# A change to a kernel

A Trainium2 kernel in Tile. Each change is traced through the code before it is run; then its result is given, and at the end why.

## The kernel

This version passes the check below. Lines that stand in the diff are not repeated here, as marked.

~~~python
from contextlib import ExitStack
import concourse.bass as bass
import concourse.tile as tile
from concourse import mybir
# ... lines 5 to 10 stand in the diff
AF = mybir.ActivationFunctionType
# ... lines 12 to 17 stand in the diff
EPS = 1e-05
@with_exitstack
def tile_decoder_layer(
    ctx: ExitStack,
    tc: tile.TileContext,
    x: bass.AP,
    enc: bass.AP,
    mask: bass.AP,
    Wq: bass.AP,
    bq: bass.AP,
    Wk: bass.AP,
    bk: bass.AP,
    Wv: bass.AP,
    bv: bass.AP,
    Wo: bass.AP,
    bo: bass.AP,
    W_cross: bass.AP,
    shift_weights: bass.AP,
    gate: bass.AP,
    xWq: bass.AP,
    xWk: bass.AP,
    xWv: bass.AP,
    xWo: bass.AP,
    w_gate: bass.AP,
    w_up: bass.AP,
    w_down: bass.AP,
    out: bass.AP,
):
    nc = tc.nc
    B, S, D = x.shape
    S2 = enc.shape[1]
    H = gate.shape[0]
    HD = D // H
    MS = shift_weights.shape[1]
# ... lines 52 to 65 stand in the diff
    ps = ctx.enter_context(tc.tile_pool(name="ps", bufs=2, space=PSUM))
    def pair():
        return pp.tile([P, 2, CH], F32, tag="pair", name="pair")
    def single():
# ... lines 70 to 120 stand in the diff
            nc.sync.dma_start(
                xt[:, n * QT : (n + 1) * QT, :],
                x[b, n * CH : (n + 1) * CH, :].rearrange("(t p) d -> p t d", p=P),
            )
        return xt
    x_next = load_x(0)
    stage_cm = tc.tile_pool(name="stage", bufs=1)
    stage = stage_cm.__enter__()
    def rows_in(src, n, dt, tag, eng):
        t = stage.tile([P, n, src.shape[1]], dt, tag=tag, name=tag)
        eng.dma_start(t, src.rearrange("(n p) f -> p n f", p=P))
        return t
    wq_n = rows_in(Wq, NC, F32, "wq_n", nc.sync)
    wk_n = rows_in(Wk, NC, F32, "wk_n", nc.scalar)
    wv_n = rows_in(Wv, NC, F32, "wv_n", nc.sync)
    wo_n = rows_in(Wo, NC, F32, "wo_n", nc.scalar)
    gt = stage.tile([P, NC], F32, name="gt")
# ... lines 138 to 147 stand in the diff
                gt[:, c : c + 1],
                gate[hs].unsqueeze(1).unsqueeze(2).to_broadcast([HPC, HD, 1]),
            )
            nc.sync.dma_start(
# ... lines 152 to 168 stand in the diff
            tz = stage.tile([P, HD, MS], F32, tag="tz", name="tz", bufs=2)
            nc.vector.tensor_copy(tz, sw[:, c, :].unsqueeze(1).to_broadcast([P, HD, MS]))
            nc.gpsimd.affine_select(
                out=tz, in_=tz, compare_op=ALU.is_equal, fill=0.0, base=-HD * h,
                pattern=[[-1, HD], [1, MS]], channel_multiplier=1,
            )
            nc.vector.tensor_reduce(mm[:, h, :], tz, AX.X, ALU.add)
        nc.vector.tensor_scalar(mm, mm, g1[:, c : c + 1], None, ALU.mult)
        wg_ = stage.tile([P, HD], F32, tag="wg_", name="wg_", bufs=2)
        nc.vector.tensor_scalar(wg_, wc[:, c, :], gs[:, c : c + 1], None, ALU.mult)
        nc.vector.tensor_tensor(
# ... lines 180 to 214 stand in the diff
            for i in range(n):
                nc.tensor.transpose(
# ... lines 217 to 249 stand in the diff
                nc.tensor.transpose(
                    t[:, b * S2 : (b + 1) * S2],
                    en[:, b, c * P : (c + 1) * P],
# ... lines 253 to 285 stand in the diff
        for i in range(QT):
            nc.vector.bn_stats(st[:, i, :], xt[:, n * QT + i, :])
            nc.vector.bn_aggr(mv[:, i, :], st[:, i, :])
        ve = small.tile([P, QT], F32, tag="ve", name="ve")
        nc.vector.tensor_scalar(ve, mv[:, :, 1], EPS, None, ALU.add)
        rs = small.tile([P, QT], F32, tag="rs", name="rs")
        nc.gpsimd.tensor_tensor(rs, ve, mhalf[:, :QT], ALU.pow)
        t = pair()
        for i in range(QT):
            xn = wk3.tile([P, D], F32, tag="xn", name="xn")
            nc.vector.tensor_scalar(
                xn, xt[:, n * QT + i, :], mv[:, i, 0:1], rs[:, i : i + 1],
                ALU.subtract, ALU.mult,
            )
            for c in range(NC):
# ... lines 301 to 324 stand in the diff
            for c in range(NC):
# ... lines 326 to 332 stand in the diff
            for c in range(NC):
                nc.tensor.matmul(
                    t[:, i, :], aT[:, c, i * P : (i + 1) * P], w[:, c, :],
                    start=(c == 0), stop=(c == NC - 1),
# ... lines 337 to 493 stand in the diff
                for k in range(2):
                    nc.vector.copy_predicated(
                        sc[:, k], mk[:, n * QT + i, :].unsqueeze(1).to_broadcast([P, 4, S2]),
                        neg_c.unsqueeze(2).to_broadcast([P, 4, S2]),
# ... lines 498 to 504 stand in the diff
                nc.scalar.activation(pr, pr, AF.Exp)
                t = pair().rearrange("p a (j q) -> p a j q", q=P)
# ... lines 507 to 527 stand in the diff
                    nc.tensor.matmul(
# ... lines 529 to 541 stand in the diff
        nc.vector.tensor_tensor(xs, t, xs, ALU.add)
        nc.sync.dma_start(
            out[b, n * CH : (n + 1) * CH, :].rearrange("(t p) d -> p t d", p=P), xs
        )
    for b in range(B):
        xt = x_next
        mk = xpool.tile([P, NT, S2], U8, tag="mk", name=f"mk{b}")
# ... lines 549 to 562 stand in the diff
            ffn(b, xt, n)
_INS = [
    "x", "ctx_1024", "mask_BxSxS2_bk1",
    "L0_attn_Wq", "L0_attn_bq", "L0_attn_Wk", "L0_attn_bk", "L0_attn_Wv", "L0_attn_bv",
    "L0_attn_Wo", "L0_attn_bo", "L0_attn_W_cross", "L0_attn_shift_weights", "L0_attn_gate",
    "L0_xattn_Wq", "L0_xattn_Wk", "L0_xattn_Wv", "L0_xattn_Wo",
    "L0_ffn_w_gate", "L0_ffn_w_up", "L0_ffn_w_down",
]
_OUT = ((4, 1024, 256), "float32")
def kernel(**inputs):
    import numpy as _np
    import concourse.bacc as _bacc
    import concourse.tile as _tile
    from concourse import mybir as _mybir
    from concourse.bass_utils import run_bass_kernel_spmd as _run
    nc = _bacc.Bacc("TRN2", target_bir_lowering=False, num_devices=1)
    arrays, args = {}, []
    for name in _INS:
        a = _np.ascontiguousarray(inputs[name])
        arrays[f"in_{name}_dram"] = a
        args.append(nc.dram_tensor(f"in_{name}_dram", a.shape, _mybir.dt.from_np(a.dtype), kind="ExternalInput").ap())
    shape, dtype = _OUT
    args.append(nc.dram_tensor("out_dram", shape, _mybir.dt.from_np(_np.dtype(dtype)), kind="ExternalOutput").ap())
    with _tile.TileContext(nc) as tc:
        tile_decoder_layer(tc, *args)
    r = _run(nc, [arrays], core_ids=[0])
    return r.results[0]["out_dram"]
~~~

## The check

Each version is built for the chip and then run in the instruction-level simulator with its race detector on. The run must end, and the outputs must be finite and agree with the reference within bounds. A version can fail by a data race, a semaphore race, a deadlock, NaN or inf, wrong values, a read of memory that it has not written, or a refusal by the build. The simulator fills memory that was never written with NaN and refuses most reads of bytes that still belong to an earlier tile. Tile gives a tile its slot at its first write; tiles of one tag take their slots in the order in which the code first writes them, while other ready work may be reordered; a deadlock over slots is found when the kernel is built.

## Change 1, to the kernel above

~~~diff
--- before.py
+++ after.py
@@ -5,6 +5,7 @@
 from concourse.masks import make_identity
 from concourse._compat import with_exitstack
 F32 = mybir.dt.float32
+F32R = mybir.dt.float32r
 BF16 = mybir.dt.bfloat16
 I32 = mybir.dt.int32
 U8 = mybir.dt.uint8
@@ -12,6 +13,7 @@
 ALU = mybir.AluOpType
 AX = mybir.AxisListType
 PSUM = bass.MemoryType.PSUM
+ENG = mybir.EngineType
 P = 128
 CAUSAL = -1.0e30
 NEG = -1000000000.0
@@ -52,14 +54,17 @@
     HID = w_gate.shape[0]
     NC = D // P
     NG = H // 4
+    NHP = H // 2
     NT = S // P
     CH = 512
     NQ = S // CH
     QT = CH // P
     NH = HID // P
     HPC = P // HD
+    NA = HPC // 2
     SCALE = HD ** (-0.5)
     W = 32
+    V1 = HD + 1
     SB = B * S2
     const = ctx.enter_context(tc.tile_pool(name="const", bufs=1))
     pp = ctx.enter_context(tc.tile_pool(name="pp", bufs=3, space=PSUM))
@@ -70,51 +75,78 @@
         return ps.tile([P, CH], F32, tag="single", name="single")
     ident = const.tile([P, P], F32, name="ident")
     make_identity(nc, ident)
-    ident_b = const.tile([P, P], BF16, name="ident_b")
-    nc.vector.tensor_copy(ident_b, ident)
-    mask_qk = const.tile([P, P], BF16, name="mask_qk")
-    mask_kq = const.tile([P, P], BF16, name="mask_kq")
-    for m, cm, st in ((mask_qk, 1, -1), (mask_kq, -1, 1)):
-        nc.gpsimd.memset(m, 0.0)
-        nc.gpsimd.affine_select(
-            out=m, in_=m, compare_op=ALU.is_ge, fill=CAUSAL, base=0,
-            pattern=[[st, P]], channel_multiplier=cm,
-        )
+    perm = const.tile([P, P], F32, name="perm")
+    nc.vector.tensor_copy(
+        perm.rearrange("p (j f a) -> p j f a", j=2, f=HD),
+        ident.rearrange("p (a j f) -> p j f a", j=2, f=HD),
+    )
+    id2 = const.tile([P, 2, P], BF16, name="id2")
+    cm_qk = const.tile([P, 2, P], BF16, name="cm_qk")
+    cm_kq = const.tile([P, 2, P], BF16, name="cm_kq")
+    for half in range(2):
+        for r in range(2):
+            rows = slice(64 * r, 64 * r + 64)
+            nc.gpsimd.memset(id2[rows, half], 1.0)
+            nc.gpsimd.affine_select(
+                out=id2[rows, half], in_=id2[rows, half], compare_op=ALU.is_equal,
+                fill=0.0, base=64 * half, pattern=[[-1, P]], channel_multiplier=1,
+            )
+            for m, sgn in ((cm_qk, 1), (cm_kq, -1)):
+                nc.gpsimd.memset(m[rows, half], 0.0)
+                nc.gpsimd.affine_select(
+                    out=m[rows, half], in_=m[rows, half], compare_op=ALU.is_ge,
+                    fill=CAUSAL, base=64 * half * sgn, pattern=[[-sgn, P]],
+                    channel_multiplier=sgn,
+                )
     neg_c = const.tile([P, 1], F32, name="neg_c")
     nc.vector.memset(neg_c, NEG)
     mhalf = const.tile([P, NT], F32, name="mhalf")
     nc.vector.memset(mhalf, -0.5)
-    NMP = 2
-    mpads = []
-    for i in range(NMP):
-        m = const.tile([P, QT, P], F32, name=f"mpad{i}")
-        nc.gpsimd.memset(m, 0.0)
-        mpads.append(m)
+    blk = const.tile([P, HPC], F32, name="blk")
+    nc.gpsimd.memset(blk, 1.0)
+    for sgn, base in ((1, 0), (-1, HD - 1)):
+        nc.gpsimd.affine_select(
+            out=blk, in_=blk, compare_op=ALU.is_ge, fill=0.0, base=base,
+            pattern=[[-HD * sgn, HPC]], channel_multiplier=sgn,
+        )
+    mpad = const.tile([P, QT, P], F32, name="mpad")
+    nc.gpsimd.memset(mpad, 0.0)
+    odd = const.tile([P, 1], F32, name="odd")
+    nc.gpsimd.memset(odd, 0.0)
+    sel_f = const.tile([P, 2, P], F32, name="sel_f")
+    nc.gpsimd.memset(sel_f, 0.0)
+    for p in range(2):
+        for j in range(2):
+            for d, v in ((0, 1.0), (1, -1.0)):
+                nc.gpsimd.affine_select(
+                    out=sel_f[:, p], in_=sel_f[:, p], compare_op=ALU.not_equal, fill=v,
+                    base=-(64 * j + 2 * p + d), pattern=[[0, P]], channel_multiplier=1,
+                )
+            nc.gpsimd.affine_select(
+                out=odd, in_=odd, compare_op=ALU.not_equal, fill=1.0,
+                base=-(64 * j + 2 * p + 1), pattern=[[0, 1]], channel_multiplier=1,
+            )
+    sel = const.tile([P, 2, P], F32R, name="sel")
+    nc.vector.tensor_copy(sel, sel_f)
     bo_b = const.tile([P, D], F32, name="bo_b")
     nc.scalar.dma_start(bo_b, bo.partition_broadcast(P))
     bv_b = const.tile([P, D], F32, name="bv_b")
     nc.scalar.dma_start(bv_b, bv.partition_broadcast(P))
-    bqp = const.tile([P, NG], F32, name="bqp")
-    bkp = const.tile([P, NG], F32, name="bkp")
-    wqT = const.tile([P, NC, NG * P], F32, name="wqT")
-    wkT = const.tile([P, NC, NG * P], F32, name="wkT")
+    bqp = const.tile([P, NC], F32, name="bqp")
+    bkp = const.tile([P, NC], F32, name="bkp")
+    wqT = const.tile([P, NC, D], F32, name="wqT")
+    wkT = const.tile([P, NC, D], F32, name="wkT")
     wvT = const.tile([P, NC, D], F32, name="wvT")
     woT = const.tile([P, NC, D], F32, name="woT")
-    xwq = const.tile([P, NC, NG * P], F32, name="xwq")
+    xwq = const.tile([P, NC, D], F32, name="xwq")
     xwo = const.tile([P, NC, D], F32, name="xwo")
-    k2T = const.tile([P, NG, SB], F32, name="k2T")
-    k2d = const.tile([P, NG, 4, S2], F32, name="k2d")
-    nc.gpsimd.memset(k2d, 0.0)
-    v2 = const.tile([S2, B, H, W], F32, name="v2")
+    k2T = const.tile([P, NC, SB], F32, name="k2T")
+    k2d = const.tile([P, NC, HPC, S2], F32, name="k2d")
+    v2 = const.tile([S2, B, H * V1 + W - V1], F32, name="v2")
     wgT = const.tile([P, NC, HID], F32, name="wgT")
     wuT = const.tile([P, NC, HID], F32, name="wuT")
     wdT = const.tile([P, NH, D], F32, name="wdT")
     xpool = ctx.enter_context(tc.tile_pool(name="xpool", bufs=2))
-    big = ctx.enter_context(tc.tile_pool(name="big", bufs=1))
-    qpool = ctx.enter_context(tc.tile_pool(name="qpool", bufs=2))
-    wk2 = ctx.enter_context(tc.tile_pool(name="wk2", bufs=2))
-    wk3 = ctx.enter_context(tc.tile_pool(name="wk3", bufs=3))
-    small = ctx.enter_context(tc.tile_pool(name="small", bufs=4))
     def load_x(b):
         xt = xpool.tile([P, NT, D], F32, tag="x", name=f"x{b}")
         for n in range(NQ):
@@ -138,10 +170,11 @@
     sw = stage.tile([P, NC, MS], F32, name="sw")
     wc = stage.tile([P, NC, HD], F32, name="wc")
     bqn = stage.tile([P, NC], F32, name="bqn")
-    nc.vector.memset(bkp, 1.0)
+    bkn = stage.tile([P, NC], F32, name="bkn")
     nc.scalar.dma_start(wc, W_cross.rearrange("(c h) f g -> (h f) c g", c=NC))
     with nc.allow_non_contiguous_dma(reason="small vectors, once"):
         nc.scalar.dma_start(bqn, bq.rearrange("(c p) -> p c", p=P))
+        nc.sync.dma_start(bkn, bk.rearrange("(c p) -> p c", p=P))
         for c in range(NC):
             hs = slice(c * HPC, (c + 1) * HPC)
             nc.scalar.dma_start(
@@ -152,17 +185,11 @@
                 sw[:, c, :],
                 shift_weights[hs].unsqueeze(1).to_broadcast([HPC, HD, MS]),
             )
-        for j in range(4):
-            nc.sync.dma_start(
-                bkp[W * j : W * j + HD, :],
-                bk.rearrange("(g j f) -> j f g", j=4, f=HD)[j],
-            )
     gs = stage.tile([P, NC], F32, name="gs")
     nc.scalar.activation(gs, gt, AF.Sigmoid)
     g1 = stage.tile([P, NC], F32, name="g1")
     nc.vector.tensor_scalar(g1, gs, -1.0, 1.0, ALU.mult, ALU.add)
-    bd = stage.tile([P, NC, HPC, W], F32, name="bd")
-    nc.vector.memset(bd, 0.0)
+    bd = stage.tile([P, NC, P], F32, name="bd")
     for c in range(NC):
         mm = stage.tile([P, HPC, HD], F32, tag="mm", name="mm", bufs=2)
         for h in range(HPC):
@@ -180,35 +207,32 @@
             mm, mm, wg_.unsqueeze(1).to_broadcast([P, HPC, HD]), ALU.add
         )
         nc.vector.tensor_scalar(mm, mm, SCALE, None, ALU.mult)
-        nc.gpsimd.affine_select(
-            out=mm, in_=mm, compare_op=ALU.is_ge, fill=0.0, base=0,
-            pattern=[[-HD, HPC], [0, HD]], channel_multiplier=1,
+        nc.vector.tensor_tensor(
+            mm, mm, blk.unsqueeze(2).to_broadcast([P, HPC, HD]), ALU.mult
         )
-        nc.gpsimd.affine_select(
-            out=mm, in_=mm, compare_op=ALU.is_ge, fill=0.0, base=HD - 1,
-            pattern=[[HD, HPC], [0, HD]], channel_multiplier=-1,
+        nc.vector.tensor_copy(
+            bd[:, c, :].rearrange("p (j f a) -> p j f a", j=2, f=HD),
+            mm.rearrange("p (a j) f -> p j f a", j=2),
         )
-        nc.vector.tensor_copy(bd[:, c, :, 0:HD], mm)
-    bdf = bd.rearrange("p c h w -> p c (h w)")
-    HW = HPC * W
     for ec in range(NC):
         t = single()
         for c in range(NC):
             nc.tensor.matmul(
-                t[:, c * HW : (c + 1) * HW],
+                t[:, c * P : (c + 1) * P],
                 wq_n[:, c, ec * P : (ec + 1) * P],
-                bdf[:, c, :],
+                bd[:, c, :],
                 start=True, stop=True,
             )
-        nc.vector.tensor_copy(wqT[:, ec, :], t)
+        nc.vector.tensor_copy(wqT[:, ec, :], t[:, :D])
     t = single()
-    for g in range(NG):
-        c, o = divmod(g * P, HW)
+    for c in range(NC):
         nc.tensor.matmul(
-            t[:, g : g + 1], bdf[:, c, o : o + P], bqn[:, c : c + 1],
-            start=True, stop=True,
+            t[:, c : c + 1], bd[:, c, :], bqn[:, c : c + 1], start=True, stop=True
         )
-    nc.vector.tensor_copy(bqp, t[:, 0:NG])
+    nc.vector.tensor_copy(bqp, t[:, :NC])
+    t = single()
+    nc.tensor.matmul(t[:, :NC], perm, bkn, start=True, stop=True)
+    nc.vector.tensor_copy(bkp, t[:, :NC])
     def transposed(src, n, put):
         for fc in range(src.shape[2] // P):
             t = pair().rearrange("p a b -> p (a b)")
@@ -217,33 +241,36 @@
                     t[:, i * P : (i + 1) * P], src[:, i, fc * P : (fc + 1) * P], ident
                 )
             put(fc, t[:, : n * P])
-    nc.vector.memset(wkT, 0.0)
-    transposed(
-        wk_n, NC,
-        lambda fc, t: nc.vector.tensor_copy(
-            wkT[:, fc, :].rearrange("p (h w) -> p h w", w=W)[:, :, 0:HD],
-            t.rearrange("p (h w) -> p h w", w=HD),
-        ),
-    )
+    def put_k(fc, t):
+        for c in range(NC):
+            nc.vector.tensor_copy(
+                wkT[:, fc, c * P : (c + 1) * P].rearrange("p (j f a) -> p j f a", j=2, f=HD),
+                t[:, c * P : (c + 1) * P].rearrange("p (a j f) -> p j f a", j=2, f=HD),
+            )
+    transposed(wk_n, NC, put_k)
     transposed(wv_n, NC, lambda fc, t: nc.vector.tensor_copy(wvT[:, fc, :], t))
     transposed(wo_n, NC, lambda fc, t: nc.vector.tensor_copy(woT[:, fc, :], t))
     stage_cm.__exit__(None, None, None)
-    def late_weights(late):
-        raw = late.tile([P, 3, NC, D], F32, tag="raw", name="raw")
-        for k, w in enumerate((xWq, xWk, xWv)):
-            nc.sync.dma_start(raw[:, k], w.rearrange("(n p) f -> p n f", p=P))
+    qk = ctx.enter_context(tc.tile_pool(name="qk", bufs=2))
+    w4 = ctx.enter_context(tc.tile_pool(name="w4", bufs=4))
+    wes = ctx.enter_context(tc.tile_pool(name="wes", bufs=5))
+    wk2 = ctx.enter_context(tc.tile_pool(name="wk2", bufs=2))
+    wk3 = ctx.enter_context(tc.tile_pool(name="wk3", bufs=3))
+    small = ctx.enter_context(tc.tile_pool(name="small", bufs=4))
+    def wide(shape, name, dt=F32):
+        return w4.tile(shape, dt, tag="w4", name=name)
+    def late_weights():
+        raw = []
+        for k, w in enumerate((xWk, xWv)):
+            r = wide([P, NC, D], "raw")
+            nc.sync.dma_start(r, w.rearrange("(n p) f -> p n f", p=P))
+            raw.append(r)
+        nc.sync.dma_start(xwq, xWq.rearrange("(n p) f -> p n f", p=P))
         nc.sync.dma_start(xwo, xWo.rearrange("(n p) f -> p n f", p=P))
-        en = wk2.tile([P, QT, D], F32, tag="nat", name="en")[:S2, :B, :]
+        en = wes.tile([P, 2, CH], F32, tag="es", name="en").rearrange("p a b -> p (a b)")
+        en = en.rearrange("p (b d) -> p b d", d=D)[:S2, :B, :]
         nc.sync.dma_start(en, enc.rearrange("b s d -> s b d"))
-        xwk = late.tile([P, NC, NG * P], F32, tag="raw", name="xwk")
-        for dst, k in ((xwq, 0), (xwk, 1)):
-            nc.gpsimd.memset(dst, 0.0)
-            for c in range(NC):
-                nc.gpsimd.tensor_copy(
-                    dst[:, c, :].rearrange("p (h w) -> p h w", w=W)[:, :, 0:HD],
-                    raw[:, k, c, :].rearrange("p (h w) -> p h w", w=HD),
-                )
-        enT = wk2.tile([P, NC, CH], F32, tag="aT", name="enT")[:, :, :SB]
+        enT = wes.tile([P, 2, CH], F32, tag="es", name="enT")[:, :, :SB]
         for c in range(NC):
             t = single()
             for b in range(B):
@@ -253,33 +280,42 @@
                     ident[:S2, :S2],
                 )
             nc.vector.tensor_copy(enT[:, c, :], t[:, :SB])
-        for g in range(NG):
+        for k in range(NC):
             t = single()
             for c in range(NC):
                 nc.tensor.matmul(
-                    t[:, :SB], xwk[:, c, g * P : (g + 1) * P], enT[:, c, :],
+                    t[:, :SB], raw[0][:, c, k * P : (k + 1) * P], enT[:, c, :],
                     start=(c == 0), stop=(c == NC - 1),
                 )
-            nc.vector.tensor_copy(k2T[:, g, :], t[:, :SB])
+            nc.vector.tensor_copy(k2T[:, k, :], t[:, :SB])
         nc.gpsimd.memset(v2, 1.0)
         for b in range(B):
             t = single()
             for c in range(NC):
                 nc.tensor.matmul(
-                    t[:S2, :D], enT[:, c, b * S2 : (b + 1) * S2], raw[:, 2, c, :],
+                    t[:S2, :D], enT[:, c, b * S2 : (b + 1) * S2], raw[1][:, c, :],
                     start=(c == 0), stop=(c == NC - 1),
                 )
             nc.vector.tensor_copy(
-                v2[:, b, :, 0:HD], t[:S2, :D].rearrange("p (h w) -> p h w", w=HD)
-            )
-        for w, wT, n in ((w_gate, wgT, NH), (w_up, wuT, NH), (w_down, wdT, NC)):
-            wi = late.tile([P, n, w.shape[1]], I32, tag="raw", name="wi")
-            nc.sync.dma_start(wi, w.rearrange("(n p) f -> p n f", p=P))
-            wf = late.tile([P, n, w.shape[1]], F32, tag="raw", name="wf")
-            nc.vector.tensor_scalar(wf, wi, 1.0 / 127.0, None, ALU.mult)
-            transposed(
-                wf, n, lambda fc, t, wT=wT: nc.vector.tensor_copy(wT[:, fc, :], t)
-            )
+                v2[:, b, : H * V1].rearrange("p (h w) -> p h w", w=V1)[:, :, 0:HD],
+                t[:S2, :D].rearrange("p (h w) -> p h w", w=HD),
+            )
+        for w, wT in ((w_gate, wgT), (w_up, wuT), (w_down, wdT)):
+            n_all, f = w.shape[0] // P, w.shape[1]
+            step = max(1, 1024 // f)
+            for n0 in range(0, n_all, step):
+                n = min(step, n_all - n0)
+                rows = w[n0 * P : (n0 + n) * P, :].rearrange("(n p) f -> p n f", p=P)
+                wi = wide([P, n, f], "wi", I32)
+                nc.sync.dma_start(wi, rows)
+                wf = wide([P, n, f], "wf")
+                nc.vector.tensor_scalar(wf, wi, 1.0 / 127.0, None, ALU.mult)
+                transposed(
+                    wf, n,
+                    lambda fc, t, wT=wT, n0=n0, n=n: nc.vector.tensor_copy(
+                        wT[:, fc, n0 * P : (n0 + n) * P], t
+                    ),
+                )
     def layer_norm_T(xt, n):
         st = small.tile([P, QT, nc.vector.BN_STATS_DIM], F32, tag="st", name="st")
         mv = small.tile([P, QT, nc.vector.BN_AGGR_DIM], F32, tag="mv", name="mv")
@@ -301,24 +337,30 @@
                 nc.tensor.transpose(
                     t[:, c, i * P : (i + 1) * P], xn[:, c * P : (c + 1) * P], ident
                 )
-        xnT = wk2.tile([P, NC, CH], F32, tag="xnT", name="xnT")
+        xnT = wide([P, NC, CH], "xnT")
         nc.scalar.copy(xnT, t)
         return xnT
-    def normalise(acc, nat, g):
+    def normalise(acc):
         aS = wk2.tile([P, CH], F32, tag="aS", name="aS")
         nc.vector.tensor_copy(aS, acc)
-        t = single()
-        for i in range(QT):
-            nc.tensor.transpose(t[:, i * P : (i + 1) * P], aS[:, i * P : (i + 1) * P], ident)
-        tv = t.rearrange("p (i j w) -> p i j w", j=4, w=W)
-        rd = small.tile([P, QT, 4], F32, tag="rd", name="rd")
-        nc.vector.reciprocal(rd, tv[:, :, :, HD])
-        nc.vector.tensor_tensor(
-            nat[:, :, g * 4 * HD : (g + 1) * 4 * HD].rearrange("p i (j w) -> p i j w", w=HD),
-            tv[:, :, :, 0:HD],
-            rd.unsqueeze(3).to_broadcast([P, QT, 4, HD]),
-            ALU.mult,
-        )
+        def rest(nat, g):
+            t = single()
+            for i in range(QT):
+                nc.tensor.transpose(
+                    t[:, i * P : (i + 1) * P], aS[:, i * P : (i + 1) * P], ident
+                )
+            tv = t.rearrange("p (i j w) -> p i j w", j=4, w=W)
+            rd = small.tile([P, QT, 4], F32, tag="rd", name="rd")
+            nc.vector.reciprocal(rd, tv[:, :, :, HD])
+            nc.vector.tensor_tensor(
+                nat[:, :, g * 4 * HD : (g + 1) * 4 * HD].rearrange(
+                    "p i (j w) -> p i j w", w=HD
+                ),
+                tv[:, :, :, 0:HD],
+                rd.unsqueeze(3).to_broadcast([P, QT, 4, HD]),
+                ALU.mult,
+            )
+        return rest
     def out_proj(nat, w, xt, n):
         t = pair()
         for i in range(QT):
@@ -326,7 +368,7 @@
                 nc.tensor.transpose(
                     t[:, c, i * P : (i + 1) * P], nat[:, i, c * P : (c + 1) * P], ident
                 )
-        aT = wk2.tile([P, NC, CH], F32, tag="aT", name="aT")
+        aT = wide([P, NC, CH], "aT")
         nc.scalar.copy(aT, t)
         t = pair().rearrange("p a (i d) -> p (a i) d", d=D)
         for i in range(QT):
@@ -337,157 +379,210 @@
                 )
         xs = xt[:, n * QT : (n + 1) * QT, :]
         nc.vector.tensor_tensor(xs, t, xs, ALU.add)
-    turn = [0]
-    def self_attention(xt):
-        kTs = big.tile([P, NG, S], F32, tag="kT", name="kT")
-        vs = big.tile([P, NT, H, W], F32, tag="vs", name="vs")
-        nc.gpsimd.memset(vs[:, :, :, HD:W], 1.0)
-        def project(n):
-            xnT = layer_norm_T(xt, n)
-            qT = qpool.tile([P, NG, CH], F32, tag="qT", name="qT")
-            for g in range(NG):
-                t = pair()
-                for k, w in enumerate((wqT, wkT)):
-                    for c in range(NC):
-                        nc.tensor.matmul(
-                            t[:, k, :], w[:, c, g * P : (g + 1) * P], xnT[:, c, :],
-                            start=(c == 0), stop=(c == NC - 1),
+    def spread(t, bias, order, name):
+        y = wide([P, NC, CH], "y")
+        for c in range(NC):
+            nc.scalar.activation(y[:, c, :], t[:, c, :], AF.Identity, bias=bias[:, c : c + 1])
+        hi = wk2.tile([P, NC, CH], F32R, tag="hi", name="hi", bufs=1)
+        nc.vector.tensor_copy(hi, y)
+        lo = wk2.tile([P, NC, CH], F32R, tag="lo", name="lo", bufs=1)
+        nc.gpsimd.tensor_tensor(lo, y, hi.bitcast(F32), ALU.subtract)
+        o = qk.tile([P, NHP, CH], F32R, tag=name, name=name)
+        for r, part in ((0, hi), (1, lo)):
+            for c in range(NC):
+                for k in [k for k in range(4) if order[k] == r]:
+                    for j in range(2):
+                        nc.sync.dma_start(
+                            o[64 * j + HD * k : 64 * j + HD * (k + 1), NA * c : NA * (c + 1), :].bitcast(F32),
+                            part[64 * j : 64 * (j + 1), c, :].bitcast(F32),
                         )
-                nc.scalar.activation(
-                    qT[:, g, :], t[:, 0, :], AF.Identity, bias=bqp[:, g : g + 1]
-                )
-                nc.scalar.activation(
-                    kTs[:, g, n * CH : (n + 1) * CH], t[:, 1, :],
-                    AF.Identity, bias=bkp[:, g : g + 1],
-                )
-            t = pair().rearrange("p a (i d) -> p (a i) d", d=D)
-            for i in range(QT):
+        return o
+    def project(xt, n):
+        xnT = layer_norm_T(xt, n)
+        got = []
+        for w, bias, order, name in (
+            (wqT, bqp, (0, 0, 1, 1), "q"), (wkT, bkp, (0, 1, 0, 1), "k"),
+        ):
+            t = pair()
+            for k in range(NC):
                 for c in range(NC):
                     nc.tensor.matmul(
-                        t[:, i, :], xnT[:, c, i * P : (i + 1) * P], wvT[:, c, :],
+                        t[:, k, :], w[:, c, k * P : (k + 1) * P], xnT[:, c, :],
                         start=(c == 0), stop=(c == NC - 1),
                     )
-            for i in range(QT):
-                nc.vector.tensor_tensor(
-                    vs[:, n * QT + i, :, 0:HD],
-                    t[:, i, :].rearrange("p (h w) -> p h w", w=HD),
-                    bv_b.rearrange("p (h w) -> p h w", w=HD),
-                    ALU.add,
-                )
-            xs = xt[:, n * QT : (n + 1) * QT, :]
-            nc.gpsimd.tensor_tensor(
-                xs, xs, bo_b.unsqueeze(1).to_broadcast([P, QT, D]), ALU.add
-            )
-            return qT
-        def maxima(n, g, qT):
-            mp = mpads[turn[0] % NMP]
-            turn[0] += 1
-            mpv = mp.rearrange("p i (j w) -> p i j w", w=W)[:, :, :, HD]
+            got.append(spread(t, bias, order, name))
+        vs = qk.tile([P, QT, H * V1 + W - V1], F32, tag="v", name="vs")
+        nc.gpsimd.memset(vs, 1.0)
+        t = pair().rearrange("p a (i d) -> p (a i) d", d=D)
+        for i in range(QT):
+            for c in range(NC):
+                nc.tensor.matmul(
+                    t[:, i, :], xnT[:, c, i * P : (i + 1) * P], wvT[:, c, :],
+                    start=(c == 0), stop=(c == NC - 1),
+                )
+        for i in range(QT):
+            nc.vector.tensor_tensor(
+                vs[:, i, : H * V1].rearrange("p (h w) -> p h w", w=V1)[:, :, 0:HD],
+                t[:, i, :].rearrange("p (h w) -> p h w", w=HD),
+                bv_b.rearrange("p (h w) -> p h w", w=HD),
+                ALU.add,
+            )
+        xs = xt[:, n * QT : (n + 1) * QT, :]
+        nc.gpsimd.tensor_tensor(
+            xs, xs, bo_b.unsqueeze(1).to_broadcast([P, QT, D]), ALU.add
+        )
+        return (*got, vs)
+    def self_attention(xt):
+        qkv = [project(xt, n) for n in range(NQ)]
+        steps = [(n, g) for n in range(NQ) for g in range(NG)]
+        shifts = {}
+        def maxima(n, g):
+            q = qkv[n][0]
             nk = n + 1
-            mt = None
-            if nk > 1:
-                mt = small.tile([P, QT, 4, nk], F32, tag="mt", name="mt")
+            mt = small.tile([P, QT, 2, 2, nk], F32, tag="mt", name="mt")
             for i in range(QT):
                 for kc in range(nk):
+                    k = qkv[kc][1]
                     w = CH if kc < n else (i + 1) * P
-                    for jp in range(2):
+                    for p in range(2):
+                        hp = 2 * g + p
                         t = pair()
-                        for jj in range(2):
-                            r = slice(W * (2 * jp + jj), W * (2 * jp + jj + 1))
+                        for j in range(2):
+                            r = slice(64 * j, 64 * j + 64)
                             nc.tensor.matmul(
-                                t[:, jj, :w], qT[r, g, i * P : (i + 1) * P],
-                                kTs[r, g, kc * CH : kc * CH + w],
+                                t[:, j, :w], q[r, hp, i * P : (i + 1) * P], k[r, hp, :w],
                                 start=True, stop=True,
                             )
                         if kc == n:
-                            for jj in range(2):
+                            for half in range(2):
+                                for j in range(2):
+                                    r = slice(64 * j, 64 * j + 64)
+                                    nc.tensor.matmul(
+                                        t[:, j, w - P : w], id2[r, half], cm_qk[r, half],
+                                        start=False, stop=True, skip_group_check=True,
+                                    )
+                        nc.vector.tensor_reduce(mt[:, i, :, p, kc], t[:, :, :w], AX.X, ALU.max)
+                        yield
+            mv = mt.rearrange("q i j p k -> q (i j) p k")
+            dst = mpad.rearrange("q i (j r) -> q (i j) r", j=2)[:, :, 0:4].rearrange(
+                "q m (p d) -> q m p d", d=2
+            )
+            sh = [P, QT * 2, 2, 2]
+            if nk == 1:
+                nc.vector.tensor_copy(dst, mv[:, :, :, 0].unsqueeze(3).to_broadcast(sh))
+            else:
+                nc.vector.tensor_tensor(
+                    dst, mv[:, :, :, 0].unsqueeze(3).to_broadcast(sh),
+                    mv[:, :, :, 1].unsqueeze(3).to_broadcast(sh), ALU.max,
+                )
+            yield
+            t = single()
+            for i in range(QT):
+                nc.tensor.transpose(t[:, i * P : (i + 1) * P], mpad[:, i, :], ident)
+            mh = wk2.tile([P, CH], F32R, tag="mh", name="mh", bufs=1)
+            nc.scalar.copy(mh, t)
+            ms = wk2.tile([P, CH], F32R, tag="ms", name="ms")
+            nc.vector.scalar_tensor_tensor(
+                ms, t, odd, mh.bitcast(F32), ALU.mult, ALU.subtract
+            )
+            shifts[n, g] = ms
+            yield
+        def all_maxima():
+            for n, g in steps:
+                yield from maxima(n, g)
+        ahead = all_maxima()
+        lag = []
+        def pull(count):
+            for _ in range(count):
+                next(ahead, None)
+        def flush(keep):
+            while len(lag) > keep:
+                lag.pop(0)()
+        def attend(n, g, nat):
+            q = qkv[n][0]
+            ms = shifts.pop((n, g))
+            acc = []
+            nk = (n + 1) * QT
+            for kb in range(nk):
+                kc, ki = divmod(kb, QT)
+                k, vs = qkv[kc][1], qkv[kc][2]
+                lo = max(kb - n * QT, 0) * P
+                for p in range(2):
+                    hp = 2 * g + p
+                    t = pair()
+                    for j in range(2):
+                        r = slice(64 * j, 64 * j + 64)
+                        nc.tensor.matmul(
+                            t[:, j, lo:], k[r, hp, ki * P : (ki + 1) * P], q[r, hp, lo:],
+                            start=True, stop=False,
+                        )
+                    for j in range(2):
+                        r = slice(64 * j, 64 * j + 64)
+                        nc.tensor.matmul(
+                            t[:, j, lo:], sel[r, p, :], ms[r, lo:], start=False, stop=True
+                        )
+                    if kb >= n * QT:
+                        for half in range(2):
+                            for j in range(2):
+                                r = slice(64 * j, 64 * j + 64)
                                 nc.tensor.matmul(
-                                    t[:, jj, w - P : w], ident_b, mask_qk,
+                                    t[:, j, lo : lo + P], id2[r, half], cm_kq[r, half],
                                     start=False, stop=True, skip_group_check=True,
                                 )
-                        js = slice(2 * jp, 2 * jp + 2)
-                        if nk > 1:
-                            nc.vector.tensor_reduce(mt[:, i, js, kc], t[:, :, :w], AX.X, ALU.max)
-                        else:
-                            nc.vector.tensor_reduce(
-                                mpv[:, i, js], t[:, :, :w], AX.X, ALU.max, negate=True
+                    es = wes.tile([P, 2, CH], F32, tag="es", name="es")
+                    nc.scalar.activation(es[:, :, lo:], t[:, :, lo:], AF.Exp)
+                    pull(1)
+                    def weigh(p=p, kb=kb, ki=ki, lo=lo, es=es, vs=vs):
+                        if not acc:
+                            acc.append(single())
+                        for j in range(2):
+                            h = 4 * g + 2 * p + j
+                            jj = 2 * p + j
+                            nc.tensor.matmul(
+                                acc[0][W * jj : W * (jj + 1), lo:],
+                                vs[:, ki, V1 * h : V1 * h + W], es[:, j, lo:],
+                                start=(kb == 0), stop=(kb == nk - 1),
                             )
-            if nk > 1:
-                nc.vector.tensor_reduce(mpv, mt, AX.X, ALU.max, negate=True)
-            t = single()
-            for i in range(QT):
-                nc.tensor.transpose(t[:, i * P : (i + 1) * P], mp[:, i, :], ident)
-            qa = wk2.tile([P, CH], F32, tag="qa", name="qa")
-            nc.vector.tensor_tensor(qa, t, qT[:, g, :], ALU.add)
-            return qa
-        def attend(n, g, qa, nat):
-            acc = single()
-            nk = (n + 1) * QT
-            for jp in range(2):
-                for kb in range(nk):
-                    lo = max(kb - n * QT, 0) * P
-                    t = pair()
-                    for jj in range(2):
-                        r = slice(W * (2 * jp + jj), W * (2 * jp + jj + 1))
-                        nc.tensor.matmul(
-                            t[:, jj, lo:], kTs[r, g, kb * P : (kb + 1) * P], qa[r, lo:],
-                            start=True, stop=True,
-                        )
-                    if kb >= n * QT:
-                        for jj in range(2):
-                            nc.tensor.matmul(
-                                t[:, jj, lo : lo + P], ident_b, mask_kq,
-                                start=False, stop=True, skip_group_check=True,
-                            )
-                    es = wk3.tile([P, 2, CH], F32, tag="es", name="es")
-                    nc.scalar.activation(es[:, :, lo:], t[:, :, lo:], AF.Exp)
-                    for jj in range(2):
-                        j = 2 * jp + jj
-                        nc.tensor.matmul(
-                            acc[W * j : W * (j + 1), lo:], vs[:, kb, 4 * g + j, :],
-                            es[:, jj, lo:],
-                            start=(kb == 0), stop=(kb == nk - 1),
-                        )
-            normalise(acc, nat, g)
-        steps = [(n, g) for n in range(NQ) for g in range(NG)]
-        qT = project(0)
-        qa = maxima(0, 0, qT)
+                    lag.append(weigh)
+                    flush(2)
+            rest = []
+            lag.append(lambda: rest.append(normalise(acc[0])))
+            pull(2)
+            lag.append(lambda: None)
+            lag.append(lambda: rest[0](nat, g))
+        pull(2 * 4 + 2)
         nat = None
-        for k, (n, g) in enumerate(steps):
-            ahead = None
-            if k + 1 < len(steps):
-                if steps[k + 1][1] == 0:
-                    qT = project(n + 1)
-                ahead = maxima(*steps[k + 1], qT)
+        for n, g in steps:
             if g == 0:
-                nat = wk2.tile([P, QT, D], F32, tag="nat", name="nat")
-            attend(n, g, qa, nat)
+                nat = wide([P, QT, D], "nat")
+            while (n, g) not in shifts:
+                pull(1)
+            attend(n, g, nat)
             if g == NG - 1:
-                out_proj(nat, woT, xt, n)
-            qa = ahead
+                lag.append(lambda nat=nat, n=n: out_proj(nat, woT, xt, n))
+        flush(0)
     def cross_attention(b, xt, mk, n):
         xnT = layer_norm_T(xt, n)
-        q2 = qpool.tile([P, NG, CH], F32, tag="qT", name="q2")
+        q2 = wide([P, NC, CH], "q2")
+        t = pair()
+        for k in range(NC):
+            for c in range(NC):
+                nc.tensor.matmul(
+                    t[:, k, :], xwq[:, c, k * P : (k + 1) * P], xnT[:, c, :],
+                    start=(c == 0), stop=(c == NC - 1),
+                )
+        nc.scalar.activation(q2, t, AF.Copy, scale=SCALE)
+        nat = wide([P, QT, D], "nat")
         for gp in range(NG // 2):
-            t = pair()
-            for k in range(2):
-                g = 2 * gp + k
-                for c in range(NC):
-                    nc.tensor.matmul(
-                        t[:, k, :], xwq[:, c, g * P : (g + 1) * P], xnT[:, c, :],
-                        start=(c == 0), stop=(c == NC - 1),
-                    )
-            nc.scalar.activation(q2[:, 2 * gp : 2 * gp + 2, :], t, AF.Copy, scale=SCALE)
-        nat = wk2.tile([P, QT, D], F32, tag="nat", name="nat")
-        for gp in range(NG // 2):
-            pT = late.tile([S2, 2, 4, CH], F32, tag="hp", name="pT")
+            pT = [
+                wes.tile([P, 2, CH], F32, tag="es", name="pT")[:S2] for _ in range(4)
+            ]
             for i in range(QT):
                 t = pair()
                 for k in range(2):
-                    g = 2 * gp + k
                     nc.tensor.matmul(
-                        t[:, k, : 4 * S2], q2[:, g, i * P : (i + 1) * P],
-                        k2d[:, g].rearrange("p j k -> p (j k)"),
+                        t[:, k, : 4 * S2], q2[:, gp, i * P : (i + 1) * P],
+                        k2d[:, gp, 4 * k : 4 * k + 4].rearrange("p j k -> p (j k)"),
                         start=True, stop=True,
                     )
                 sc = t[:, :, : 4 * S2].rearrange("p k (j s) -> p k j s", s=S2)
@@ -498,7 +593,7 @@
                     )
                 mx = small.tile([P, 2, 4], F32, tag="mx", name="mx")
                 nc.vector.tensor_reduce(mx, sc, AX.X, ALU.max)
-                pr = wk3.tile([P, 2, 4, S2], F32, tag="pr", name="pr")
+                pr = wk2.tile([P, 2, 4, S2], F32, tag="pr", name="pr")
                 nc.vector.tensor_tensor(
                     pr, sc, mx.unsqueeze(3).to_broadcast([P, 2, 4, S2]), ALU.subtract
                 )
@@ -507,21 +602,30 @@
                 for k in range(2):
                     for j in range(4):
                         nc.tensor.transpose(t[:S2, k, j, :], pr[:, k, j, :], ident)
-                nc.scalar.copy(pT[:, :, :, i * P : (i + 1) * P], t[:S2])
+                for k in range(2):
+                    for jp in range(2):
+                        nc.scalar.copy(
+                            pT[2 * k + jp][:, :, i * P : (i + 1) * P],
+                            t[:S2, k, 2 * jp : 2 * jp + 2, :],
+                        )
             for k in range(2):
                 g = 2 * gp + k
                 acc = single()
                 for j in range(4):
+                    h = 4 * g + j
                     nc.tensor.matmul(
-                        acc[W * j : W * (j + 1), :], v2[:, b, 4 * g + j, :], pT[:, k, j, :],
+                        acc[W * j : W * (j + 1), :], v2[:, b, V1 * h : V1 * h + W],
+                        pT[2 * k + j // 2][:, j % 2, :],
                         start=True, stop=True,
                     )
-                normalise(acc, nat, g)
+                normalise(acc)(nat, g)
         out_proj(nat, xwo, xt, n)
     def ffn(b, xt, n):
         xnT = layer_norm_T(xt, n)
-        hT = late.tile([P, NH, CH], F32, tag="hp", name="hT")
+        hT = []
         for hc in range(NH):
+            if hc % 2 == 0:
+                hT.append(wes.tile([P, 2, CH], F32, tag="es", name="hT"))
             t = pair()
             for k, w in enumerate((wgT, wuT)):
                 for c in range(NC):
@@ -529,13 +633,14 @@
                         t[:, k, :], w[:, c, hc * P : (hc + 1) * P], xnT[:, c, :],
                         start=(c == 0), stop=(c == NC - 1),
                     )
-            nc.scalar.activation(hT[:, hc, :], t[:, 0, :], AF.Silu)
-            nc.vector.tensor_tensor(hT[:, hc, :], hT[:, hc, :], t[:, 1, :], ALU.mult)
+            h = hT[hc // 2][:, hc % 2, :]
+            nc.scalar.activation(h, t[:, 0, :], AF.Silu)
+            nc.vector.tensor_tensor(h, h, t[:, 1, :], ALU.mult)
         t = pair().rearrange("p a (i d) -> p (a i) d", d=D)
         for i in range(QT):
             for hc in range(NH):
                 nc.tensor.matmul(
-                    t[:, i, :], hT[:, hc, i * P : (i + 1) * P], wdT[:, hc, :],
+                    t[:, i, :], hT[hc // 2][:, hc % 2, i * P : (i + 1) * P], wdT[:, hc, :],
                     start=(hc == 0), stop=(hc == NH - 1),
                 )
         xs = xt[:, n * QT : (n + 1) * QT, :]
@@ -549,14 +654,15 @@
         nc.sync.dma_start(mk, mask[b].rearrange("(t p) s -> p t s", p=P))
         if b + 1 < B:
             x_next = load_x(b + 1)
-        self_attention(xt)
+        with tc.manual_schedule(engines={ENG.PE}):
+            self_attention(xt)
         if b == 0:
-            with tc.tile_pool(name="raw", bufs=2) as raw:
-                late_weights(raw)
-            late = ctx.enter_context(tc.tile_pool(name="late", bufs=1))
-        for j in range(4):
-            r = slice(W * j, W * (j + 1))
-            nc.gpsimd.tensor_copy(k2d[r, :, j, :], k2T[r, :, b * S2 : (b + 1) * S2])
+            late_weights()
+        for c in range(NC):
+            nc.gpsimd.tensor_tensor(
+                k2d[:, c], k2T[:, c, b * S2 : (b + 1) * S2].unsqueeze(1).to_broadcast([P, HPC, S2]),
+                blk.unsqueeze(2).to_broadcast([P, HPC, S2]), ALU.mult,
+            )
         for n in range(NQ):
             cross_attention(b, xt, mk, n)
         for n in range(NQ):
~~~

### Trace

1. Hunks in order.
- F32R, ENG, NHP, NA, V1 are added.
- Constants: `perm`, `id2`, `cm_qk`, `cm_kq`, `blk`, one `mpad`, `odd`, `sel`. Weights lose the 32-padding; v2 gets stride V1.
- Pools big, qpool, wk2, wk3, small leave the top; qk(2), w4(4), wes(5), wk2, wk3, small open after `stage`.
- `bkn`, `bd`, `put_k`: permuted columns.
- `late_weights` moves to tags w4 and es.
- `normalise` is split; xnT, aT go to w4.
- `spread`, `project`: F32R hi/lo, SBUF-to-SBUF DMAs into tags q, k.
- `maxima` becomes a generator; `attend` defers work through `lag`.
- Cross-attention and ffn use w4, es.
- `manual_schedule` on PE; k2d is built with `blk`.

2. Sizes. D=256, NC=2, S=1024, NQ=2, QT=4. The old `tensor_copy(wqT[:, ec, :], t)` gives NG*P=512, so NG=4, H=16, HD=16, HPC=8, NA=4, NHP=8, V1=17. The v row is 272+15=287; head 15 reads 255:287, in bounds. The memset to 1.0 supplies the denominator column at offset 16.

3. Layout. Column (j,f,a) of chunk c is head 8c+2a+j. In `spread` the destination is `o[64j+16k : +16, 4c:4c+4, :]` (16×4×512), the source 64 partitions × 512 in (f,a) order; element counts and order agree. Pair hp=4c+a, half j is head 2hp+j, and `h = 4*g+2*p+j` equals 2(2g+p)+j. Orders (0,0,1,1) and (0,1,0,1) give hh+hl+lh+ll, the full product. All 128 partitions and 8 pairs are written. `perm` as lhsT gives bkp[(j,f,a)] = bkn[(a,j,f)], matching `put_k`.

4. Dtype of those DMAs. Both sides are bitcast to F32, so no cast is asked of the sync queue; the Trainium skill, "DMA: Bandwidth & Descriptors", ties casts to GpSimd. The matmul then reads `o` as F32R though a DMA wrote it as F32. The Trainium skill does not say whether the build accepts that; it stays an open risk, as does F32R on 64-row tiles.

5. Shift. mt[q,i,j,p,kc] is written for every i, kc, p. `dst` puts the maximum in columns 64j+2p+d. After the transpose, ms = t*odd − mh: even row −mh, odd row m−mh. `sel` has +1 on the even row, −1 on the odd: −mh−(m−mh) = −m. Other rows of mpad are zero from the memset. Correct.

6. Masks. For rows 64:128 the result depends on whether `channel_multiplier` counts from the operand's first partition. Counting locally, id2[r,half][p,m]=1 at m=64·half+p, and cm_qk keeps 64·half+p−m≥0, which is causal. Both r halves are built by separate instructions with the same base, which fits only local counting; the Trainium skill does not say which holds.

7. PSUM flags and banks. Row tile j always writes `t[:, j]`, its own bank. In `acc`, jj selects quadrant 32jj; `start=(kb == 0)` clears only that quadrant, as the Trainium skill, "PSUM — Partial Sum Buffer", states for zero regions. Groups stay independent.

8. Pull counts. maxima(0,g) yields 8+2=10 times, maxima(1,g) 16+2=18. `pull(10)` completes (0,0). attend(0,g) pulls 8+2=10, completing the next step's shift. attend(0,3) pulls 10 of 18 for (1,0); the while loop pulls 8 more. attend(1,g) pulls 16+2=18. So `ms` has at most two live tiles; bufs=2 holds. The write of ms(s+1) comes at pull 10, after all reads of ms(s−1).

9. Tag single (2 slots). At the end of attend(s): lag = [w_a, w_b, norm]; acc(s) is live; `pull(2)` takes the second single for the mpad transposes, freed by mh and ms. lag becomes [w_a, w_b, norm, None, rest]. First trip of attend(s+1) appends w0, flush(2) runs w_a, w_b, norm, None: acc(s) is freed by the aS copy. The second trip runs rest (single t, freed by its vector ops); the third runs w0, taking acc(s+1). Never above two. With out_proj appended at g=3, the first flush runs through rest, and out_proj follows on the next trip, using pairs only.

10. Tag es (5 slots). Live at most: two pending weighs plus the new one, three or four. Tag pair (3): in `maxima` and `attend` each t is freed by its reduce or exp, which depends on no later PE work.

11. Tag w4 in self-attention. project(0): xnT0, y, y (each y freed after hi/lo); project(1): xnT1, y, y. xnT0 is read by the v matmuls before project(1) needs it free. Then nat0 and its aT, later nat1 and its aT: at most two live. For the next batch, q slots free after the previous attention, earlier in PE order.

12. w4 elsewhere. late_weights: raw0, raw1, wi, wf is four; raw frees after the v2 matmuls, which need en and enT (es, two slots). Each wi is at most 1024 elements wide when f≤1024; for w_down f=HID, step = max(1, 1024//HID). Cross-attention: xnT, q2, nat, aT is four, and xnT and q2 are already free. No cycle.

13. es in cross-attention and ffn. Four pT per gp are live of five; the next four wait only on the acc matmuls. In ffn all NH/2 hT tiles stay live until the down matmuls; that needs NH≤10, HID≤1280. HID is not printed.

14. Cross-attention values. q2[:, gp] holds heads 8gp..8gp+7 in natural order; k2d[:, c, h] is masked by blk[p,h]=1 for 16h≤p≤16h+15. Score k, j is head 8gp+4k+j = 4g+j, matching v2. k2d is fully written each batch, so its memset is not missed.

15. SBUF, KiB per partition, with HID unprinted. const without the ffn weights: ident, perm 1; id2, cm 1.5; mpad 2; sel_f, sel 2; biases 2; six weights 12; v2 4.5; k2T 8·SB B and k2d 64·S2 B (S2≤128: at most 4 and 8). About 37. ffn weights 24·HID B: 24 at HID=1024. xpool 16+2. qk: q 32, k 32, v 9. w4 16, wes 20. wk2: aS 4, hi 4, lo 4, mh 2, ms 4, pr up to 8. wk3 3; small about 1. Worst total about 218 against roughly 208 usable per the Trainium skill, "SBUF — State Buffer". With S2=64: k2T 2, k2d 4, pr 4, mk 1, giving about 207; a smaller HID lowers it further. S2 and HID are not printed, so the total cannot be closed.

16. Weighing. No race, slot cycle or index fault follows from the printed lines. Open risks: SBUF space, the build's handling of F32R operands written by a bitcast DMA, and the affine_select partition origin. The riskiest new access is the matmul read of `o`; its coverage is closed by the loops over r, c, k, j in `spread`, and the dtype of the DMAs that fill it, though not of the read, by `.bitcast(F32)` on both sides. The forecast is a pass, with a build refusal the likeliest alternative.

Verdict before the run: it passes the check (chance of passing: 57 in 100).

### Result

The version passed the check. It also gave the right result on a Trainium2 chip.

## Why change 1 passed

A near version produced NaN or inf:

~~~text
NonfiniteError: dt.float32@pair_638_set:[[1024, 128], [1, 1024]]_acted has 271 nonfinite elements, 0.206756591796875%
~~~

From that version to this one (the hunks that bear on the fault; one other is left out):

~~~diff
--- before.py
+++ after.py
@@ -82,5 +82,6 @@
     )
     id2 = const.tile([P, 2, P], BF16, name="id2")
-    cm2 = const.tile([P, 2, P], BF16, name="cm2")
+    cm_qk = const.tile([P, 2, P], BF16, name="cm_qk")
+    cm_kq = const.tile([P, 2, P], BF16, name="cm_kq")
     for half in range(2):
         for r in range(2):
@@ -91,9 +92,11 @@
                 fill=0.0, base=64 * half, pattern=[[-1, P]], channel_multiplier=1,
             )
-            nc.gpsimd.memset(cm2[rows, half], 0.0)
-            nc.gpsimd.affine_select(
-                out=cm2[rows, half], in_=cm2[rows, half], compare_op=ALU.is_ge,
-                fill=CAUSAL, base=64 * half, pattern=[[-1, P]], channel_multiplier=1,
-            )
+            for m, sgn in ((cm_qk, 1), (cm_kq, -1)):
+                nc.gpsimd.memset(m[rows, half], 0.0)
+                nc.gpsimd.affine_select(
+                    out=m[rows, half], in_=m[rows, half], compare_op=ALU.is_ge,
+                    fill=CAUSAL, base=64 * half * sgn, pattern=[[-sgn, P]],
+                    channel_multiplier=sgn,
+                )
     neg_c = const.tile([P, 1], F32, name="neg_c")
     nc.vector.memset(neg_c, NEG)
@@ -519,12 +522,14 @@
                             t[:, j, lo:], sel[r, p, :], ms[r, lo:], start=False, stop=True
                         )
+                    if kb >= n * QT:
+                        for half in range(2):
+                            for j in range(2):
+                                r = slice(64 * j, 64 * j + 64)
+                                nc.tensor.matmul(
+                                    t[:, j, lo : lo + P], id2[r, half], cm_kq[r, half],
+                                    start=False, stop=True, skip_group_check=True,
+                                )
                     es = wes.tile([P, 2, CH], F32, tag="es", name="es")
                     nc.scalar.activation(es[:, :, lo:], t[:, :, lo:], AF.Exp)
-                    if kb >= n * QT:
-                        nc.gpsimd.affine_select(
-                            out=es[:, :, lo : lo + P], in_=es[:, :, lo : lo + P],
-                            compare_op=ALU.is_ge, fill=0.0, base=0,
-                            pattern=[[0, 2], [1, P]], channel_multiplier=-1,
-                        )
                     pull(1)
                     def weigh(p=p, kb=kb, ki=ki, lo=lo, es=es, vs=vs):
~~~

The weakest place is `nc.scalar.activation(es[:, :, lo:], t[:, :, lo:], AF.Exp)` in `attend`. The shift comes from `maxima`, which masks with `cm_qk`, so it is the maximum over allowed keys only. In the diagonal block, a key after the query can score far above that maximum.

What keeps it finite is the matmul `id2[r, half], cm_kq[r, half]` under `if kb >= n * QT`, placed before the Exp. `cm_kq` keeps m − (64·half + p) ≥ 0 and adds `CAUSAL` = −1e30 elsewhere, so those entries exponentiate to 0. The rule comes from the code: an entry the maximum did not cover and that can score far above it must not reach Exp as it is; here it is masked before Exp.

The near version had no `cm_kq`. It ran Exp on unmasked scores and zeroed them afterwards with `affine_select(... fill=0.0 ...)`. Its message names a `pair` tile with `_acted`, likely this Exp. The count is 271 of 128 × 1024 = 131072 elements, 0.2068%. The full 1024 width fits `lo` = 0, likely the first diagonal block of a chunk.

The message shows that an intermediate non-finite value stops the run. The later select would likely have overwritten those entries with 0, so whether the near version would be wrong on a chip is not shown.

The trace in hindsight. Step 16 decided the pass on mostly sound index, slot and bank traces, but Exp overflow was never examined. Step 6 traced `cm_qk` only, and step 16 named the read of `o` as riskiest.

Step 8 is partly false: "The write of ms(s+1) comes at pull 10" holds for n = 0 shifts only. For n = 1 it is pull 18 (16 + 2). Two slots still suffice. Step 9 has the same gap: at the end of attend(0,3), `pull(2)` makes only pulls 9 and 10 of the 18 for (1,0), so the `while (n, g) not in shifts` loop takes the second `single`. The count stays at two.

Steps 13 and 15 rested on unprinted HID and S2, and step 6 on a guessed partition origin. The build and chip run settle SBUF space, NH ≤ 10, F32R operands filled by bitcast DMA, and local counting in `affine_select`.

To carry over. When an attention rewrite takes the row maximum over causally allowed keys only, check that the mask reaches the diagonal block's scores before the Exp and in that block's orientation (keys on partitions here). Zeroing after the Exp lets the uncovered entries overflow first.
